# Set-up phase of the narrow path reworked: transposed x staged in the WV buffers, first loads split over two queues, late s products and work order rearranged

A Trainium2 kernel in raw Bass, reviewed for correctness before it was run.

## The reference

~~~python
import numpy as np
import jax
import jax.numpy as jnp
def _softmax(x, axis=-1):
    return jax.nn.softmax(x, axis=axis)
def _gelu(x):
    return jax.nn.gelu(x, approximate=True)
def _silu(x):
    return jax.nn.silu(x)
def _sigmoid(x):
    return jax.nn.sigmoid(x)
def _layernorm(x, axis=-1, eps=1e-5):
    m = jnp.mean(x, axis=axis, keepdims=True)
    v = jnp.var(x, axis=axis, keepdims=True)
    return (x - m) / jnp.sqrt(v + eps)
def _scatter_add(tgt, idx, src, axis=0):
    return tgt.at[idx].add(src)
def _segment_sum(src, seg, n):
    return jax.ops.segment_sum(src, seg, n)
kernel_name = 'mk_adj_resnorm_d1_adj_256_312fcc'
def setup_inputs(seed: int = 0):
    np.random.seed(seed)
    _w = jnp.asarray
    def _rec_inputs():
        import jax
        import jax.numpy as jnp
        _gk = jax.random.key(seed)
        x = -0.0005207 + 1.001 * jax.random.normal(jax.random.fold_in(_gk, 1), (8192, 256), jnp.float32)
        _w = (1.0 + jnp.arange(8192, dtype=jnp.float32)) ** -0.5
        _w = _w / _w.mean()
        _pij = jnp.clip(0.00390625 * _w[:, None] * _w[None, :], 0.0, 1.0)
        _a = jax.random.uniform(jax.random.fold_in(_gk, 2), (8192, 8192)) < _pij
        adj = _a.astype(jnp.int32)
        return x, adj
    x, adj = _rec_inputs()
    def _L0_gnn_setup():
        import jax, jax.numpy as jnp
        import numpy as np
        N_NODES = 8192
        IN_F = 256
        OUT_F = 256
        ALPHA = 0.2
        key = jax.random.key(seed)
        k1, k2, k3, k4 = jax.random.split(key, 4)
        X = jax.random.normal(k1, (N_NODES, IN_F), dtype=jnp.float32)
        A = jax.random.randint(k2, (N_NODES, N_NODES), 0, 2, dtype=jnp.int32)
        W = jax.random.normal(k3, (OUT_F, IN_F), dtype=jnp.float32) * (1.0 / np.sqrt(IN_F))
        r = jax.random.normal(k4, (2 * OUT_F, 1), dtype=jnp.float32)
        return {'X': X, 'A': A, 'W': W, 'r': r}
    _L0_gnn_all = _L0_gnn_setup()
    _L0_gnn_in = {k: v for k, v in _L0_gnn_all.items() if k in ('W', 'r', )}
    del _L0_gnn_all
    return {
        "x": x,
        "adj": adj,
        "L0_gnn_W": _L0_gnn_in["W"],
        "L0_gnn_r": _L0_gnn_in["r"],
    }
def reference(x, adj, L0_gnn_W, L0_gnn_r):
    import jax
    import jax.numpy as jnp
    def _L0_gnn_ref(X, A, W, r):
        import jax, jax.numpy as jnp
        import numpy as np
        N_NODES = 8192
        IN_F = 256
        OUT_F = 256
        ALPHA = 0.2
        Wh = X @ W.T
        F_out = Wh.shape[-1]
        r_src = r[:F_out, 0]
        r_dst = r[F_out:, 0]
        s_i = Wh @ r_src
        s_j = Wh @ r_dst
        e = s_i[:, None] + s_j[None, :]
        e = jnp.where(e >= 0, e, ALPHA * e)
        e = jnp.where(A == 0, -jnp.inf, e)
        attention = jax.nn.softmax(e, axis=1)
        output = attention @ Wh
        return jax.nn.gelu(output, approximate=False)
    x = _layernorm(x + _L0_gnn_ref(x, adj, L0_gnn_W, L0_gnn_r), axis=-1)
    return x
_drawn_inputs = setup_inputs
def setup_inputs(seed=0):
    import zlib
    import numpy as np
    out = dict(_drawn_inputs(seed))
    spreads = {}
    factors = {}
    for name, (base, spread) in spreads.items():
        noise = np.random.default_rng([zlib.crc32(name.encode()), seed]).standard_normal(out[name].shape)
        drawn = base * np.exp(spread * noise) if base else spread * noise
        out[name] = jnp.asarray(drawn.astype(out[name].dtype))
    for name, factor in factors.items():
        out[name] = (out[name] * factor).astype(out[name].dtype)
    return out
~~~

## The kernel before

This version passed the check below.

Parts that the change does not touch are left out, as marked.

~~~python
import concourse.bass as bass
from concourse import mybir
from contextlib import ExitStack
F32 = mybir.dt.float32
I32 = mybir.dt.int32
ALU = mybir.AluOpType
ACT = mybir.ActivationFunctionType
AX = mybir.AxisListType
P = 128
ALPHA = 0.2
EPS = 1e-5
REDUCE_MAX = bass.bass_isa.ReduceOp.max
BANK = 512
BF16 = mybir.dt.bfloat16
U8 = mybir.dt.uint8
F32R = mybir.dt.float32r
U32 = mybir.dt.uint32
LEVEL = 54.0
MAX_SPREAD = 120.0
MAX_S = 100.0
MAX_WH = 1e9
GATE = 255.0
def narrow_path(nc, sems, x, adj, W, r, out, w_rows, taken, s_done):
    N, FIN = x.shape
    FOUT = W.shape[0]
    NC = N // P
    NB = N // BANK
    NAH = NB // 2
    RT = BANK // P
    PC = 8
    CP = NC // PC
    GP = CP // 2
    GB = GP * PC
    KT = FIN // P
    OT = FOUT // P
    HC = FOUT + 2
    ctx = ExitStack()
    with ctx:
        def sb(name, shape, dt=F32):
            return ctx.enter_context(nc.sbuf_tensor(name, shape, dt))
        def sem(name):
            return sems.enter_context(nc.semaphore(name))
# ... lines 43 to 46 left out
        Pw = [sb(f"Pw{i}", [P, 2, BANK]) for i in range(4)]
        S = sb("S", [P, NC, 2])
        V = sb("V", [P, NC])
        X = sb("X", [P, NC])
        Rc = sb("Rc", [P, NC])
        Rt = w_in[0:NC, 0, 0:P]
        size = sb("size", [P, NC // 2])
        sizes = sb("sizes", [P, 1])
        e_M = sb("e_M", [P, 1])
        red = sb("red", [P, 2])
        top = sb("top", [P, 1])
        neg_M = sb("neg_M", [P, 1])
        shift = sb("shift", [P, 1])
        fits = sb("fits", [P, 4])
        s_i_cut = sb("s_i_cut", [P, NC])
        WV_hi = sb("WV_hi", [P, NC, HC], F32R)
        WV_lo = sb("WV_lo", [P, NC, FOUT], F32R)
        adj_in = sb("adj_in", [P, 2, 16, 256], BF16)
        gates = sb("gates", [P, 2, 16, 256], U8)
        gatesT = sb("gatesT", [P, 2, BANK], U32)
        R_row = sb("R_row", [P, 2, BANK])
        P_hi = sb("P_hi", [P, 2, 2, BANK], F32R)
# ... lines 69 to 79 left out
        moments = sb("moments", [P, RT, 2])
        var_e = sb("var_e", [P, RT])
        rstd = sb("rstd", [P, RT])
        n_mean = sb("n_mean", [P, RT])
        bias = sb("bias", [P, RT])
        acc = [ctx.enter_context(nc.psum_tensor(f"acc{i}", [P, RT, BANK], F32)) for i in range(2)]
        xT_hi = P_hi[:, 1]
        xT_hi_read = P_hi[:].bitcast(F32)[:, 1]
        xT_lo = P_hi[:, 0]
        w_hi = P_lo[:, 0, :, 0:HC]
        w_hi_read = P_lo[:].bitcast(F32)[:, 0, :, 0:HC]
        w_lo = P_lo[:, 1, :, 0:HC]
        ps_w = [acc[0][:, 2, :], acc[0][:, 3, :]]
        ps_votes = acc[0][0:1, 0, HC:HC + 2]
        ps_xT = [acc[0][:, 0, :], acc[0][:, 1, :]]
        ps_wh = [half[:, :, 0:FOUT + 2] for half in (acc[1][:, 0:2], acc[1][:, 2:4], acc[0][:, 2:4])]
        ones = y[0:32, 0, 0:P]
        spread = y[0:32, 2:4, :].rearrange("p u (g n) -> p (u g) n", n=32)
        ps_s = [acc[0][:, j, 0:4] for j in range(2)]
        ps_row = acc[0][:, 0, :]
        ps_Rt = acc[0][0:NC, 1, 0:P]
        zeros = R_row[:, 0, 0:2 * P]
        gate_of = gatesT[:].bitcast(U8).rearrange("p b (i r) -> p b r i", r=4)
        hi_read = P_hi[:].bitcast(F32)
        WV_hi_read = WV_hi[:].bitcast(F32)
        s_w = sem("w_loaded")
        s_r = sem("r_loaded")
        s_warm = sem("zeros_ready")
        s_const = sem("const_ready")
        s_wT = sem("w_transposed")
        s_wTc = sem("w_copied")
        s_wl = sem("w_lo_ready")
        s_wr = sem("w_r_product")
        s_x = [sem(f"x_loaded{b}") for b in range(4)]
        s_xT = sem("x_transposed")
        s_xTc = sem("x_hi_ready")
        s_xTl = sem("x_lo_ready")
        s_wh = sem("wh_product")
        s_v = sem("v_ready")
        s_hi0 = sem("wv_hi_ready")
# ... lines 120 to 125 left out
        s_rcut = sem("row_cut")
        s_R0 = sem("first_row_ready")
        s_fit = sem("fit_step")
        s_vh = sem("v_hi_ready")
        s_vl = sem("v_lo_ready")
        s_s = sem("s_copied")
        s_red = sem("local_maxima")
        s_top = sem("global_maxima")
        s_dve = sem("vector_step")
        s_cut = sem("s_i_cut_ready")
        s_flag = sem("flag_ready")
        s_X = sem("x_factors_ready")
        s_Rc = sem("r_columns_ready")
# ... lines 139 to 165 left out
        s_o = sem("out_ready")
        s_st = sem("out_stored")
        x_m = x.rearrange("(a n q e) f -> n a q (e f)", a=4, n=NC // 4, q=32, e=4)
        x_t = x.rearrange("(a u g p s r) f -> a s r u g p f", a=4, u=RT, g=4, p=32, s=2, r=2)
        out_t = out.rearrange("(a u g p s r) f -> a s r u g p f", a=4, u=RT, g=4, p=32, s=2, r=2)
        adj_p = adj.rearrange("(a g p s r) (aj c f) -> a s r c aj p g f", a=4, g=16, p=32, s=2, r=2, aj=4, c=PC)
        def applies(eng, body):
            body()
            eng.wait_ge(s_flag, 1)
        def on_sync(sp):
            sp.sem_inc(s_st, 1)
            sp.dma_start(w_in[:], W.rearrange("(t p) k -> p t k", p=P)).then_inc(s_w, 16)
            sp.dma_start(r_in[:], r.rearrange("(u p) a -> p (u a)", p=P),
                         allow_slow_non_contiguous=True).then_inc(s_r, 16)
            for n in range(NC // 4):
                if n >= 4:
                    sp.wait_ge(s_xT, 2 * (n - 4) + 2)
                for a in range(4):
                    sp.dma_start(x_in[n % 4][32 * a:32 * a + 32].rearrange("p s f -> p (s f)"),
                                 x_m[n, a]).then_inc(s_x[n % 4], 16)
            sp.wait_ge(s_Rtc, 1)
            rows = w_rows.rearrange("(a b) (g p) -> (b g) a p", a=4, p=32)
            sp.dma_start(rows, Rt.rearrange("k (a p) -> k a p", a=4)).then_inc(s_Rst, 16)
            sp.wait_ge(s_Rst, 16)
# ... lines 190 to 219 left out
        NP = NC // 2
        def on_gpsimd(pool):
            def load(ah, r_, cp, i):
                for a in range(4):
                    pool.dma_start(adj_in[32 * a:32 * a + 32, i], adj_p[ah // 2, ah % 2, r_, 2 * cp + i, a]).then_inc(s_adj[i], 16)
            nc.gpsimd.memset(ident[:], 0.0).then_inc(s_const, 1)
            pool.wait_ge(s_const, 1)
            nc.gpsimd.affine_select(out=ident[:], in_=ident[:], compare_op=ALU.not_equal, fill=1.0,
# ... lines 228 to 241 left out
            def main():
                def residual(ah, r_, e):
                    pool.wait_ge(s_g, 4 * e + 12)
                    for u in range(RT):
                        pool.dma_start(y[:, u, :], x_t[ah // 2, ah % 2, r_, u], accum_op=ALU.add).then_inc(s_y, 16)
                def mean(e):
                    pool.wait_ge(s_sum, RT * e + RT)
                    nc.gpsimd.tensor_tensor(n_mean[:], sums[:], consts[:, 2, :], ALU.mult).then_inc(s_mean, 1)
                def scale_bias(e):
                    pool.wait_ge(s_sq, RT * e + RT)
                    nc.gpsimd.tensor_tensor(var[:], squares[:], consts[:, 3, :], ALU.mult).then_inc(s_pool, 1)
                    pool.wait_ge(s_pool, 3 * e + 1)
                    nc.gpsimd.tensor_tensor(var_e[:], var[:], consts[:, 1, :], ALU.add).then_inc(s_pool, 1)
                    pool.wait_ge(s_pool, 3 * e + 2)
                    nc.gpsimd.tensor_tensor(rstd[:], var_e[:], consts[:, 0, :], ALU.pow).then_inc(s_pool, 1)
                    pool.wait_ge(s_pool, 3 * e + 3)
                    nc.gpsimd.tensor_tensor(bias[:], n_mean[:], rstd[:], ALU.mult).then_inc(s_bias, 1)
                def block_loads(ah, r_, first=0, before=True):
                    t = 2 * ah + r_
                    for c in range(first, PC):
# ... lines 262 to 276 left out
                pool.wait_ge(s_top, 1)
                nc.gpsimd.tensor_scalar(fits[:, 0:1], top[:], red[:, 1:2], MAX_SPREAD, ALU.add, ALU.is_le).then_inc(s_fit, 1)
                nc.gpsimd.tensor_scalar(fits[:, 1:2], top[:], MAX_S, None, ALU.is_le).then_inc(s_fit, 1)
                nc.gpsimd.tensor_scalar(fits[:, 2:3], red[:, 1:2], MAX_S, None, ALU.is_le).then_inc(s_fit, 1)
                nc.gpsimd.tensor_scalar(fits[:, 3:4], sizes[:], e_M[:], MAX_WH, ALU.mult, ALU.is_le).then_inc(s_fit, 1)
                pool.wait_ge(s_fit, 4)
# ... lines 283 to 285 left out
                    nc.gpsimd.tensor_tensor(fits[:, 2 + q:3 + q], fits[:, 0:1], fits[:, 1:2], ALU.mult).then_inc(s_fit, 1)
                pool.wait_ge(s_lastvar, 1)
                nc.gpsimd.tensor_tensor(rstd[:], var_e[:], consts[:, 0, :], ALU.pow).then_inc(s_lastrs, 1)
            applies(pool, main)
            pool.drain().then_inc(s_done, 1)
        def on_scalar(act):
            act.sem_inc(s_g, 2 * RT)
            for k in range(KT):
                act.wait_ge(s_wT, k + 1)
                nc.scalar.copy(w_hi[:, k, 0:FOUT], ps_w[k][:, 0:FOUT]).then_inc(s_wTc, 1)
            def copy_x(j):
                act.wait_ge(s_xT, j + 1)
                nc.scalar.copy(xT_hi[:, j % 2, :], ps_xT[j % 2]).then_inc(s_xTc, 1)
            def high_part(j):
                act.wait_ge(s_wh, j + 1)
                nc.scalar.activation(V[:, 2 * j:2 * j + 2], ps_wh[j % 3][:, :, FOUT + 1], ACT.Exp,
                                     scale=ALPHA).then_inc(s_v, 1)
                act.wait_ge(s_v, j + 1)
                for r_ in range(2):
                    k = 2 * j + r_
                    nc.scalar.activation(WV_hi[:, k, 0:FOUT], ps_wh[j % 3][:, r_, 0:FOUT], ACT.Copy,
                                         scale=V[:, k:k + 1]).then_inc(s_hi0, 1)
            def gate(i, u):
                nc.scalar.activation(gates[:, i, 4 * u:4 * u + 4, :], adj_in[:, i, 4 * u:4 * u + 4, :], ACT.Abs,
                                     scale=GATE).then_inc(s_gate, 1)
            def late_high_part(k):
                nc.scalar.activation(WV_hi[:, k, 0:FOUT], ps_wh[(k // 2) % 3][:, k % 2, 0:FOUT], ACT.Copy,
                                     scale=V[:, k:k + 1]).then_inc(s_hi0, 1)
            copy_x(0)
            act.wait_ge(s_wr, 1)
            nc.scalar.copy(w_hi[:, :, FOUT:HC],
                           acc[1][:, 3, 0:2 * KT].rearrange("p (k c) -> p k c", c=2)).then_inc(s_wTc, 1)
            copy_x(1)
            for j in range(NP - 2):
                if j < NP - 3:
                    high_part(j)
                    copy_x(j + 2)
                else:
                    copy_x(NP - 1)
                    high_part(j)
                if j >= 8 and j % 2 == 0 and j < 24:
                    if j == 8:
                        act.wait_ge(s_adj[0], 64)
                    if j == 16:
                        act.wait_ge(s_adj[1], 64)
                    gate((j - 8) // 8, (j - 8) // 2 % GP)
            act.wait_ge(s_v, NP - 2)
            nc.scalar.copy(WV_hi[:, 0:NC - 4, FOUT], V[:, 0:NC - 4]).then_inc(s_vh, 1)
            act.wait_ge(s_s, NP)
            nc.scalar.activation(V[:, NC - 4:NC], S[:, NC - 4:NC, 1], ACT.Exp, scale=ALPHA).then_inc(s_v, 1)
            act.wait_ge(s_v, NP - 1)
            nc.scalar.copy(WV_hi[:, NC - 4:NC, FOUT], V[:, NC - 4:NC]).then_inc(s_vh, 1)
            act.wait_ge(s_dve, 2)
            nc.scalar.activation(X[:], S[:, :, 1], ACT.Exp, bias=shift[:], scale=1.0 - ALPHA).then_inc(s_X, 1)
            act.wait_ge(s_rcut, 1)
            nc.scalar.activation(R_row[:, 0, :], R_row[:, 0, :], ACT.Exp, bias=shift[:], scale=ALPHA - 1.0).then_inc(s_R0, 1)
            act.wait_ge(s_cut, 1)
            nc.scalar.activation(Rc[:].rearrange("p (r m) -> p m r", r=4),
                                 s_i_cut[:].rearrange("p (m r) -> p m r", r=4),
                                 ACT.Exp, bias=shift[:], scale=ALPHA - 1.0).then_inc(s_Rc, 1)
            act.wait_ge(s_wh, NP - 1)
            late_high_part(NC - 4)
            late_high_part(NC - 3)
            act.wait_ge(s_Rt, 1)
            nc.scalar.copy(Rt, ps_Rt).then_inc(s_Rtc, 1)
            def main():
                def gelu(e, r_, u):
# ... lines 353 to 367 left out
                def scaled(e, r_, u):
                    if u == 0:
                        act.wait_ge(s_bias, e + 1)
                    nc.scalar.activation(y[:, u, :], y[:, u, :], ACT.Identity, scale=rstd[:, u:u + 1],
                                         bias=bias[:, u:u + 1]).then_inc(s_o, 1)
                steps = {1: gelu, 3: row_sums, 5: row_squares, 7: scaled}
                def row_block(ah, r_, before=True, last=False, sizes_from=None):
                    t = 2 * ah + r_
                    for c in range(PC):
                        ahead = not (last and c == PC - 1) and (before or c > 0)
                        if ahead:
                            act.wait_ge(s_adj[1 - c % 2], 64 * (PC // 2 * t + c // 2) + 64 * (1 + c % 2))
                            act.wait_ge(s_mask, PC * t + c)
                        for u in range(GP):
                            G = GB * t + GP * c + u
                            if ahead:
                                gate(1 - c % 2, u)
                            act.wait_ge(s_p, G + 1)
                            act.wait_ge(s_free, G + 1)
                            if not before and c == 0 and u == 0:
                                act.wait_ge(s_wh, NP)
                            nc.scalar.copy(P_hi[:, u % 2], Pw[u][:]).then_inc(s_hi, 1)
                            if not before and c == 0 and u < 2:
                                late_high_part(NC - 2 + u)
                            if before and c in steps:
                                steps[c](t - 1, 1 - r_, u)
                            if sizes_from is not None and (c > 0 if before is False else c % 2 == 0):
                                n = sizes_from + (4 * c + u - 4 if before is False else 2 * c + u)
                                if n < NC // 2 and (before or n < 20):
                                    wh_size(n)
                def wh_size(n):
                    if n == NC // 2 - 2:
                        act.wait_ge(s_hi0, NC)
                    act.wait_ge(s_size, n)
                    nc.scalar.activation(unread[:], WV_hi_read[:, 2 * n:2 * n + 2, 0:FOUT], ACT.Abs,
                                         accum_out=size[:, n:n + 1]).then_inc(s_size, 1)
                row_block(0, 0, before=False, sizes_from=0)
                row_block(0, 1, sizes_from=20)
                act.wait_ge(s_size, NC // 2)
                nc.scalar.activation(size[:], size[:], ACT.Identity, accum_out=sizes[:]).then_inc(s_size, 1)
                nc.scalar.activation(e_M[:], top[:], ACT.Exp, scale=-ALPHA).then_inc(s_size, 1)
                with act.Fori(1, NAH - 1) as ah:
                    for r_ in range(2):
                        row_block(ah, r_)
# ... lines 412 to 419 left out
        def on_vector(dve):
# ... lines 421 to 424 left out
                                    gates[:, i].bitcast(U32).rearrange("p g (b n) -> p g b n", n=32)).then_inc(s_mask, 1)
            def copy_s(j):
                dve.wait_ge(s_hi0, 2 * j + 2)
                nc.vector.tensor_copy(S[:, 2 * j:2 * j + 2, :], ps_wh[j % 3][:, :, FOUT:FOUT + 2]).then_inc(s_s, 1)
            def copy_late_s(j):
                dve.wait_ge(s_s2, j - (NP - 2) + 1)
                nc.vector.tensor_copy(S[:, 2 * j:2 * j + 2, :], ps_s[j % 2].rearrange("p (r c) -> p r c", c=2)).then_inc(s_s, 1)
            def low_part_of(k):
                dve.wait_ge(s_hi0, k + 1)
                nc.vector.scalar_tensor_tensor(out=WV_lo[:, k, :], in0=ps_wh[(k // 2) % 3][:, k % 2, 0:FOUT],
                                               scalar=V[:, k:k + 1], in1=WV_hi_read[:, k, 0:FOUT],
                                               op0=ALU.mult, op1=ALU.subtract).then_inc(s_lo0, 1)
            def x_low(j):
                dve.wait_ge(s_xTc, j + 1)
                nc.vector.tensor_tensor(xT_lo[:, j % 2, :], ps_xT[j % 2], xT_hi_read[:, j % 2, :],
                                        ALU.subtract).then_inc(s_xTl, 1)
            for k in range(KT):
                dve.wait_ge(s_wTc, k + 1)
                nc.vector.tensor_tensor(w_lo[:, k, 0:FOUT], ps_w[k][:, 0:FOUT], w_hi_read[:, k, 0:FOUT],
                                        ALU.subtract).then_inc(s_wl, 1)
            x_low(0)
            dve.wait_ge(s_wTc, KT + 1)
            nc.vector.tensor_tensor(w_lo[:, :, FOUT:HC], acc[1][:, 3, 0:2 * KT].rearrange("p (k c) -> p k c", c=2),
                                    w_hi_read[:, :, FOUT:HC], ALU.subtract).then_inc(s_wl, 1)
            x_low(1)
            for j in range(NP - 3):
                low_part_of(2 * j)
                low_part_of(2 * j + 1)
                copy_s(j)
                x_low(j + 2)
                if j == 18:
                    transpose_piece(0, 0)
            x_low(NP - 1)
            copy_late_s(NP - 2)
            dve.wait_ge(s_s, NP - 2)
            row_s = S[0:32, :, 0].rearrange("p (g e) -> p g e", e=4)[:, :, 0:1]
            nc.vector.tensor_tensor(spread, ident[0:32, 0:32].unsqueeze(1).to_broadcast([32, 16, 32]),
                                    row_s.to_broadcast([32, 16, 32]), ALU.mult).then_inc(s_dg, 1)
            copy_s(NP - 3)
            copy_late_s(NP - 1)
            dve.wait_ge(s_s, NP)
            nc.vector.tensor_reduce(red[:, 0:1], S[:, :, 1], AX.X, ALU.max).then_inc(s_red, 1)
            nc.vector.tensor_reduce(red[:, 1:2], S[:, :, 1], AX.X, ALU.min, negate=True).then_inc(s_red, 1)
            low_part_of(2 * (NP - 3))
            low_part_of(2 * (NP - 3) + 1)
            dve.wait_ge(s_top, 1)
            nc.vector.tensor_scalar(neg_M[:], top[:, 0:1], -1.0, None, ALU.mult).then_inc(s_dve, 1)
            nc.vector.tensor_scalar(shift[:], top[:, 0:1], -1.0, LEVEL, ALU.mult, ALU.add).then_inc(s_dve, 1)
            dve.wait_ge(s_dve, 2)
            dve.wait_ge(s_row, 1)
            nc.vector.tensor_scalar(R_row[:, 0, :], ps_row, neg_M[:], None, ALU.max).then_inc(s_rcut, 1)
            nc.vector.tensor_scalar(s_i_cut[:], S[:, :, 0], neg_M[:], None, ALU.max).then_inc(s_cut, 1)
            dve.wait_ge(s_vh, 1)
            nc.vector.tensor_tensor(WV_hi[:, 0:NC - 4, FOUT + 1], V[:, 0:NC - 4], WV_hi_read[:, 0:NC - 4, FOUT],
                                    ALU.subtract).then_inc(s_vl, 1)
            dve.wait_ge(s_X, 1)
            def late_part(n):
                if 1 <= n <= 4:
                    low_part_of(NC - 5 + n)
                if n == 5:
                    dve.wait_ge(s_vh, 2)
                    nc.vector.tensor_tensor(WV_hi[:, NC - 4:NC, FOUT + 1], V[:, NC - 4:NC],
                                            WV_hi_read[:, NC - 4:NC, FOUT], ALU.subtract).then_inc(s_vl, 1)
            def main():
                def weights(n, r_, cp, i, u, first):
# ... lines 490 to 497 left out
                def low_part(G, u):
                    dve.wait_ge(s_hi, G + 1)
                    dve.wait_ge(s_free, G + 1)
                    nc.vector.tensor_tensor(P_lo[:, u % 2], Pw[u][:], hi_read[:, u % 2],
                                            ALU.subtract).then_inc(s_lo, 1)
                def piece(ah, r_, cp, i, first=False, den_of=None, late=False):
                    t = 2 * ah + r_
                    n = PC * t + 2 * cp + i
# ... lines 506 to 510 left out
                    for u in range(GP):
                        weights(n, r_, cp, i, u, first)
                        if first and u == 1:
                            dve.wait_ge(s_wh, NP)
                        if u > 0:
                            low_part(GP * n + (u - 1), u - 1)
                        if late and u == 1:
                            late_part(2 * cp + i)
                        if den_of is not None and u == 1:
                            dve.wait_ge(s_free, GB * den_of + GB + 2)
                            nc.vector.tensor_reduce(den[:], acc[1 - r_][:, :, FOUT:HC], AX.X, ALU.add).then_inc(s_den, 1)
                        if den_of is not None and u == 2:
                            dve.wait_ge(s_den, den_of + 1)
                            nc.vector.reciprocal(rden[:], den[:]).then_inc(s_rden, 1)
                def row_block(ah, r_, before=True):
                    t = 2 * ah + r_
                    e = t - 1 if before else None
# ... lines 528 to 544 left out
                dve.wait_ge(s_free, GB * NB + 2)
                nc.vector.tensor_reduce(den[:], acc[1][:, :, FOUT:HC], AX.X, ALU.add).then_inc(s_den, 1)
                dve.wait_ge(s_den, NB)
                nc.vector.reciprocal(rden[:], den[:]).then_inc(s_rden, 1)
                dve.wait_ge(s_vote, 1)
                nc.vector.tensor_scalar(taken[0:1, 0:1], ps_votes[:, 0:1], P - 0.5, None, ALU.is_ge).then_inc(s_flag, 1)
                dve.wait_ge(s_xr, 16 * RT)
                for u in range(RT):
                    dve.wait_ge(s_g, RT * (NB + 1) + u + 1)
                    nc.vector.tensor_tensor(y[:, u, :], y[:, u, :], x_res[:, u, :], ALU.add).then_inc(s_lasty, 1)
                    dve.wait_ge(s_lasty, u + 1)
                    nc.vector.bn_stats(stats[:, u, :], y[:, u, :]).then_inc(s_lastbn, 1)
                    dve.wait_ge(s_lastbn, u + 1)
                    nc.vector.bn_aggr(moments[:, u, :], stats[:, u, :]).then_inc(s_lastmv, 1)
                dve.wait_ge(s_lastmv, RT)
                nc.vector.tensor_scalar(var_e[:], moments[:, :, 1], EPS, None, ALU.add).then_inc(s_lastvar, 1)
                dve.wait_ge(s_lastrs, 1)
                nc.vector.scalar_tensor_tensor(out=bias[:], in0=moments[:, :, 0], scalar=-1.0, in1=rstd[:],
                                               op0=ALU.mult, op1=ALU.mult).then_inc(s_bias, 1)
                dve.wait_ge(s_bias, NB)
                for u in range(RT // 2, RT):
                    nc.vector.tensor_scalar(y[:, u, :], y[:, u, :], rstd[:, u:u + 1], bias[:, u:u + 1],
                                            ALU.mult, ALU.add).then_inc(s_lasto, 1)
            applies(dve, main)
            dve.drain().then_inc(s_done, 1)
        def on_tensor(pe):
            pe.sem_inc(s_free, 2)
            pe.wait_ge(s_warm, 1)
            for _ in range(4):
                nc.tensor.matmul(acc[1][:, 3, 0:2 * P], zeros[:, 0:P], zeros, start=True, stop=True)
            pe.wait_ge(s_w, 16)
            pe.wait_ge(s_const, 2)
            for k in range(KT):
                for t in range(OT):
                    last = nc.tensor.transpose(ps_w[k][:, bass.ts(t, P)], w_in[:, t, bass.ts(k, P)], ident[:])
                last.then_inc(s_wT, 1)
            def transpose_x(j):
                n = j // 2
                pe.wait_ge(s_x[n % 4], 64 * (n // 4 + 1))
                for r_ in range(2):
                    for k in range(KT):
                        last = nc.tensor.transpose(ps_xT[j % 2][:, bass.ts(KT * r_ + k, P)],
                                                   x_in[n % 4][:, j % 2, bass.ts(KT * r_ + k, P)], ident[:])
                last.then_inc(s_xT, 1)
            def wh_product(j):
                pe.wait_ge(s_xTc, j + 1)
                if j == 0:
                    pe.wait_ge(s_wTc, KT + 1)
                    pe.wait_ge(s_wl, KT + 1)
                if j >= 3:
                    pe.wait_ge(s_s, j - 2)
                for r_ in range(2):
                    for k in range(KT):
                        nc.tensor.matmul(ps_wh[j % 3][:, r_, :], xT_hi[:, j % 2, bass.ts(KT * r_ + k, P)],
                                         w_hi[:, k, :], start=(k == 0), stop=False)
                        nc.tensor.matmul(ps_wh[j % 3][:, r_, :], xT_hi[:, j % 2, bass.ts(KT * r_ + k, P)],
                                         w_lo[:, k, :], start=False, stop=False)
                pe.wait_ge(s_xTl, j + 1)
                for r_ in range(2):
                    for k in range(KT):
                        last = nc.tensor.matmul(ps_wh[j % 3][:, r_, :], xT_lo[:, j % 2, bass.ts(KT * r_ + k, P)],
                                                w_hi[:, k, :], start=False, stop=(k == KT - 1))
                last.then_inc(s_wh, 1)
            transpose_x(0)
            pe.wait_ge(s_r, 16)
            for k in range(KT):
                for t in range(OT):
                    last = nc.tensor.matmul(acc[1][:, 3, 2 * k:2 * k + 2], w_in[:, t, bass.ts(k, P)],
                                            r_in[:].rearrange("p (s t) -> p t s", t=OT)[:, t, :],
                                            start=(t == 0), stop=(t == OT - 1))
            last.then_inc(s_wr, 1)
            transpose_x(1)
            for j in range(NP - 2):
                wh_product(j)
                transpose_x(j + 2)
            def three_products(target, j, r_, columns):
                for k in range(KT):
                    nc.tensor.matmul(target, xT_hi[:, j % 2, bass.ts(KT * r_ + k, P)], w_hi[:, k, columns],
                                     start=(k == 0), stop=False)
                    nc.tensor.matmul(target, xT_hi[:, j % 2, bass.ts(KT * r_ + k, P)], w_lo[:, k, columns],
                                     start=False, stop=False)
                    last = nc.tensor.matmul(target, xT_lo[:, j % 2, bass.ts(KT * r_ + k, P)], w_hi[:, k, columns],
                                            start=False, stop=(k == KT - 1))
                return last
            def s_product(j):
                pe.wait_ge(s_xTl, j + 1)
                for r_ in range(2):
                    last = three_products(ps_s[j % 2][:, 2 * r_:2 * r_ + 2], j, r_, slice(FOUT, HC))
                last.then_inc(s_s2, 1)
            def late_product(j, r_):
                return three_products(ps_wh[j % 3][:, r_, 0:FOUT], j, r_, slice(0, FOUT))
            s_product(NP - 2)
            s_product(NP - 1)
            pe.wait_ge(s_dg, 1)
            pe.wait_ge(s_const, 3)
            nc.tensor.matmul(ps_row, ones, spread.rearrange("p g n -> p (g n)"), start=True, stop=True).then_inc(s_row, 1)
            late_product(NP - 2, 0)
            late_product(NP - 2, 1).then_inc(s_wh, 1)
            late_product(NP - 1, 0)
            late_product(NP - 1, 1).then_inc(s_wh, 1)
            pe.wait_ge(s_Rc, 1)
            nc.tensor.transpose(ps_Rt, Rc[:], ident[:]).then_inc(s_Rt, 1)
            def main():
                pe.wait_ge(s_vl, 1)
                pe.wait_ge(s_Rtc, 1)
                def piece(ah, r_, c, first=False, final=False):
                    for u in range(GP):
                        G = GB * (2 * ah + r_) + GP * c + u
# ... lines 653 to 669 left out
                with pe.Fori(0, NAH) as ah:
                    for r_ in range(2):
                        pe.wait_ge(s_g, 8 * ah + (4 * r_ + 4))
                        piece(ah, r_, 0, first=True)
                        with pe.Fori(1, PC - 1) as c:
                            piece(ah, r_, c)
                        pe.wait_ge(s_lo0, NC)
                        pe.wait_ge(s_vl, 2)
                        piece(ah, r_, PC - 1, final=True)
                pe.wait_ge(s_fit, 7)
                pe.wait_ge(s_g, RT * (NB + 1))
                nc.tensor.matmul(ps_votes, fits[:, 2:3], fits[:, 2:4], start=True, stop=True).then_inc(s_vote, 1)
            applies(pe, main)
            pe.drain().then_inc(s_done, 1)
        return on_sync, on_gpsimd, on_scalar, on_vector, on_tensor
def general_path(nc, sems, x, adj, W, r, out, taken, s_done):
    N, FIN = x.shape
    FOUT = W.shape[0]
    NT = N // P
    KT = FIN // P
    OT = FOUT // P
    GRP = BANK // P
    NG = NT // GRP
    ctx = ExitStack()
    with ctx:
        def sb(name, shape, dt=F32):
            return ctx.enter_context(nc.sbuf_tensor("g_" + name, shape, dt))
        def pb(name, shape):
            return ctx.enter_context(nc.psum_tensor("g_" + name, shape, F32))
        def sem(name):
            return sems.enter_context(nc.semaphore("g_" + name))
# ... lines 701 to 708 left out
        S = sb("S", [P, NT, 2])
# ... lines 710 to 712 left out
        A = sb("A", [P, N], I32)
        E = sb("E", [P, N])
        row_max = sb("row_max", [P, 3])
        ET = sb("ET", [P, 2, BANK])
# ... lines 717 to 761 left out
        def on_sync(sp):
            def body():
# ... lines 764 to 766 left out
                sp.dma_start(r_in[:], r.rearrange("(u p) a -> p (u a)", p=P),
                             allow_slow_non_contiguous=True).then_inc(s_w, 16)
                with sp.Fori(0, NT) as t:
                    sp.wait_ge(s_xT, t + 1)
                    sp.dma_start(x_in[:], x[bass.ts(t, P), :]).then_inc(s_x, 16)
                with sp.Fori(0, NT) as t:
                    sp.wait_ge(s_pm, t + 1)
                    sp.dma_start(A[:], adj[bass.ts(t, P), :]).then_inc(s_adj, 16)
                    sp.wait_ge(s_o, t + 1)
                    sp.dma_start(xres[:], x[bass.ts(t, P), :]).then_inc(s_xr, 16)
                    sp.wait_ge(s_o, t + 1 + 1)
                    sp.dma_start(out[bass.ts(t, P), :], o[:]).then_inc(s_st, 16)
                sp.wait_ge(s_st, 16 * NT + 1)
            branch(sp, body)
        def on_gpsimd(pool):
            def body():
                nc.gpsimd.memset(ident[:], 0.0).then_inc(s_const, 1)
                nc.gpsimd.memset(ones[:], 1.0).then_inc(s_const, 1)
                nc.gpsimd.memset(expo[:], -0.5).then_inc(s_const, 1)
# ... lines 786 to 793 left out
        def on_scalar(act):
            def body():
                for count in (s_whc, s_row_ok, s_cp,):
                    act.sem_inc(count, 1)
                for g in range(KT):
                    act.wait_ge(s_wT, g + 1)
                    nc.scalar.copy(w_ext[:, g, 0:FOUT], ps_t[g % 2][:, 0:FOUT]).then_inc(s_wTc, 1)
                act.wait_ge(s_wr, 1)
                nc.scalar.copy(w_ext[:, :, FOUT:FOUT + 2],
                               ps_a[:, 0:2 * KT].rearrange("p (k c) -> p k c", c=2)).then_inc(s_ext, 1)
                with act.Fori(0, NT) as t:
                    act.wait_ge(s_xT, t + 1 + 1)
                    nc.scalar.copy(xT[:], ps_t[0][:, 0:FIN].rearrange("p (k m) -> p k m", m=P)).then_inc(s_xTc, 1)
                    act.wait_ge(s_wh, t + 1)
                    nc.scalar.copy(Wh[:, t, 0:FOUT], ps_a[:, 0:FOUT])
                    nc.scalar.copy(S[:, t, :], ps_a[:, FOUT:FOUT + 2]).then_inc(s_whc, 1)
                with act.Fori(0, NT) as t:
                    act.wait_ge(s_bc, t + 1 + 1)
                    nc.scalar.copy(s_row[:, bass.ts(t, P)], ps_b[:, 0:P]).then_inc(s_row_ok, 1)
                with act.Fori(0, NT) as t:
                    act.wait_ge(s_lg, t + 1)
                    nc.scalar.activation(E[:], E[:], ACT.Exp).then_inc(s_exp, 1)
                    for g in range(NG):
                        act.wait_ge(s_tr, NG * t + (g + 1) + 1)
                        if g >= 2:
                            act.wait_ge(s_mm, NG * t + (g - 1))
                        nc.scalar.copy(ET[:, g % 2, :], ps_t[g % 2][:]).then_inc(s_cp, 1)
                    act.wait_ge(s_h, t + 1 + 1)
                    nc.scalar.activation(y[:], h[:], ACT.Gelu).then_inc(s_g, 1)
            branch(act, body)
        def on_vector(dve):
            def body():
                for count in (s_pm, s_h, s_o,):
                    dve.sem_inc(count, 1)
                with dve.Fori(0, NT) as t:
                    dve.wait_ge(s_const, 5)
                    dve.wait_ge(s_whc, NT + 1)
                    dve.wait_ge(s_bc, t + 1)
                    nc.vector.tensor_scalar(diag[:], ident[:], S[:, t, 1:2], None, ALU.mult).then_inc(s_dg, 1)
                dve.wait_ge(s_row_ok, NT + 1)
                nc.vector.tensor_reduce(s_min[:], s_row[:], AX.X, ALU.min).then_inc(s_dve, 1)
                dve.wait_ge(s_dve, 1)
                with dve.Fori(0, NT) as t:
                    STEPS = 14
# ... lines 838 to 930 left out
def layer(nc, x, adj, W, r, out):
    w_rows = nc.dram_tensor("w_rows", (x.shape[0] // BANK, BANK), F32).ap()
    with ExitStack() as sems, nc.sbuf_tensor("taken", [1, 1], I32) as taken:
        s_done = sems.enter_context(nc.semaphore("narrow_part_over"))
# ... lines 935 to 957 left out
def kernel(**inputs):
# ... lines 959 to 964 left out
    for name in ("x", "adj", "L0_gnn_W", "L0_gnn_r"):
        a = np.ascontiguousarray(inputs[name])
        arrays[f"in_{name}"] = a
        args.append(nc.dram_tensor(f"in_{name}", a.shape, mb.dt.from_np(a.dtype), kind="ExternalInput").ap())
    out = nc.dram_tensor("out", inputs["x"].shape, mb.dt.float32, kind="ExternalOutput").ap()
# ... lines 970 to 973 left out
~~~

## The change

The set-up phase, which turns x into Wh and the attention scores, should run with fewer stalls. Each transposed x pair gets its own place inside the still unused WV_hi and WV_lo rows, so the transposes can run up to three pairs ahead and P_hi is free for the main loop at once. The r load and half of the first x tile move to the ScalarE queue, and the W·r product comes before the first x transpose. The last score products use a compact four-column operand `wr`, and filler transposes keep TensorE busy until the main loop.

~~~diff
--- before.py
+++ after.py
@@ -49,8 +49,9 @@
         V = sb("V", [P, NC])
         X = sb("X", [P, NC])
         Rc = sb("Rc", [P, NC])
         Rt = w_in[0:NC, 0, 0:P]
+        s_low = sb("s_low", [P, 2, 2])
         size = sb("size", [P, NC // 2])
         sizes = sb("sizes", [P, 1])
         e_M = sb("e_M", [P, 1])
         red = sb("red", [P, 2])
@@ -58,8 +59,9 @@
         neg_M = sb("neg_M", [P, 1])
         shift = sb("shift", [P, 1])
         fits = sb("fits", [P, 4])
         s_i_cut = sb("s_i_cut", [P, NC])
+        wr = sb("wr", [P, KT, 4], F32R)
         WV_hi = sb("WV_hi", [P, NC, HC], F32R)
         WV_lo = sb("WV_lo", [P, NC, FOUT], F32R)
         adj_in = sb("adj_in", [P, 2, 16, 256], BF16)
         gates = sb("gates", [P, 2, 16, 256], U8)
@@ -82,11 +84,12 @@
         rstd = sb("rstd", [P, RT])
         n_mean = sb("n_mean", [P, RT])
         bias = sb("bias", [P, RT])
         acc = [ctx.enter_context(nc.psum_tensor(f"acc{i}", [P, RT, BANK], F32)) for i in range(2)]
-        xT_hi = P_hi[:, 1]
-        xT_hi_read = P_hi[:].bitcast(F32)[:, 1]
-        xT_lo = P_hi[:, 0]
+        WV_hi_read = WV_hi[:].bitcast(F32)
+        xT_hi = [WV_hi[:, 2 * j:2 * j + 2, :].rearrange("p k c -> p (k c)")[:, 0:BANK] for j in range(NC // 2)]
+        xT_hi_read = [WV_hi_read[:, 2 * j:2 * j + 2, :].rearrange("p k c -> p (k c)")[:, 0:BANK] for j in range(NC // 2)]
+        xT_lo = [WV_lo[:, 2 * j:2 * j + 2, :].rearrange("p k c -> p (k c)") for j in range(NC // 2)]
         w_hi = P_lo[:, 0, :, 0:HC]
         w_hi_read = P_lo[:].bitcast(F32)[:, 0, :, 0:HC]
         w_lo = P_lo[:, 1, :, 0:HC]
         ps_w = [acc[0][:, 2, :], acc[0][:, 3, :]]
@@ -94,23 +97,23 @@
         ps_xT = [acc[0][:, 0, :], acc[0][:, 1, :]]
         ps_wh = [half[:, :, 0:FOUT + 2] for half in (acc[1][:, 0:2], acc[1][:, 2:4], acc[0][:, 2:4])]
         ones = y[0:32, 0, 0:P]
         spread = y[0:32, 2:4, :].rearrange("p u (g n) -> p (u g) n", n=32)
-        ps_s = [acc[0][:, j, 0:4] for j in range(2)]
+        ps_s = [acc[0][:, j, 0:8].rearrange("p (r c) -> p r c", c=4) for j in range(2)]
         ps_row = acc[0][:, 0, :]
         ps_Rt = acc[0][0:NC, 1, 0:P]
         zeros = R_row[:, 0, 0:2 * P]
         gate_of = gatesT[:].bitcast(U8).rearrange("p b (i r) -> p b r i", r=4)
         hi_read = P_hi[:].bitcast(F32)
-        WV_hi_read = WV_hi[:].bitcast(F32)
         s_w = sem("w_loaded")
         s_r = sem("r_loaded")
         s_warm = sem("zeros_ready")
         s_const = sem("const_ready")
         s_wT = sem("w_transposed")
         s_wTc = sem("w_copied")
         s_wl = sem("w_lo_ready")
         s_wr = sem("w_r_product")
+        s_wrc = sem("w_r_columns_ready")
         s_x = [sem(f"x_loaded{b}") for b in range(4)]
         s_xT = sem("x_transposed")
         s_xTc = sem("x_hi_ready")
         s_xTl = sem("x_lo_ready")
@@ -128,8 +131,9 @@
         s_fit = sem("fit_step")
         s_vh = sem("v_hi_ready")
         s_vl = sem("v_lo_ready")
         s_s = sem("s_copied")
+        s_sl = sem("s_low_copied")
         s_red = sem("local_maxima")
         s_top = sem("global_maxima")
         s_dve = sem("vector_step")
         s_cut = sem("s_i_cut_ready")
@@ -168,20 +172,22 @@
         x_m = x.rearrange("(a n q e) f -> n a q (e f)", a=4, n=NC // 4, q=32, e=4)
         x_t = x.rearrange("(a u g p s r) f -> a s r u g p f", a=4, u=RT, g=4, p=32, s=2, r=2)
         out_t = out.rearrange("(a u g p s r) f -> a s r u g p f", a=4, u=RT, g=4, p=32, s=2, r=2)
         adj_p = adj.rearrange("(a g p s r) (aj c f) -> a s r c aj p g f", a=4, g=16, p=32, s=2, r=2, aj=4, c=PC)
+        def x_behind(j):
+            if j == 8:
+                return [10, 11]
+            return [j + 2] if j < 8 else [j + 3] if j + 3 < NC // 2 else []
         def applies(eng, body):
             body()
             eng.wait_ge(s_flag, 1)
         def on_sync(sp):
             sp.sem_inc(s_st, 1)
             sp.dma_start(w_in[:], W.rearrange("(t p) k -> p t k", p=P)).then_inc(s_w, 16)
-            sp.dma_start(r_in[:], r.rearrange("(u p) a -> p (u a)", p=P),
-                         allow_slow_non_contiguous=True).then_inc(s_r, 16)
             for n in range(NC // 4):
                 if n >= 4:
                     sp.wait_ge(s_xT, 2 * (n - 4) + 2)
-                for a in range(4):
+                for a in range(2 if n == 0 else 4):
                     sp.dma_start(x_in[n % 4][32 * a:32 * a + 32].rearrange("p s f -> p (s f)"),
                                  x_m[n, a]).then_inc(s_x[n % 4], 16)
             sp.wait_ge(s_Rtc, 1)
             rows = w_rows.rearrange("(a b) (g p) -> (b g) a p", a=4, p=32)
@@ -288,15 +294,19 @@
                 nc.gpsimd.tensor_tensor(rstd[:], var_e[:], consts[:, 0, :], ALU.pow).then_inc(s_lastrs, 1)
             applies(pool, main)
             pool.drain().then_inc(s_done, 1)
         def on_scalar(act):
+            act.dma_start(r_in[:], r.rearrange("(u p) a -> p (u a)", p=P),
+                          allow_slow_non_contiguous=True).then_inc(s_r, 16)
+            for a in range(2, 4):
+                act.dma_start(x_in[0][32 * a:32 * a + 32].rearrange("p s f -> p (s f)"), x_m[0, a]).then_inc(s_x[0], 16)
             act.sem_inc(s_g, 2 * RT)
             for k in range(KT):
                 act.wait_ge(s_wT, k + 1)
                 nc.scalar.copy(w_hi[:, k, 0:FOUT], ps_w[k][:, 0:FOUT]).then_inc(s_wTc, 1)
             def copy_x(j):
                 act.wait_ge(s_xT, j + 1)
-                nc.scalar.copy(xT_hi[:, j % 2, :], ps_xT[j % 2]).then_inc(s_xTc, 1)
+                nc.scalar.copy(xT_hi[j], ps_xT[j % 2]).then_inc(s_xTc, 1)
             def high_part(j):
                 act.wait_ge(s_wh, j + 1)
                 nc.scalar.activation(V[:, 2 * j:2 * j + 2], ps_wh[j % 3][:, :, FOUT + 1], ACT.Exp,
                                      scale=ALPHA).then_inc(s_v, 1)
@@ -310,20 +320,20 @@
                                      scale=GATE).then_inc(s_gate, 1)
             def late_high_part(k):
                 nc.scalar.activation(WV_hi[:, k, 0:FOUT], ps_wh[(k // 2) % 3][:, k % 2, 0:FOUT], ACT.Copy,
                                      scale=V[:, k:k + 1]).then_inc(s_hi0, 1)
-            copy_x(0)
             act.wait_ge(s_wr, 1)
             nc.scalar.copy(w_hi[:, :, FOUT:HC],
                            acc[1][:, 3, 0:2 * KT].rearrange("p (k c) -> p k c", c=2)).then_inc(s_wTc, 1)
+            copy_x(0)
             copy_x(1)
             for j in range(NP - 2):
-                if j < NP - 3:
-                    high_part(j)
-                    copy_x(j + 2)
-                else:
-                    copy_x(NP - 1)
-                    high_part(j)
+                high_part(j)
+                for m in x_behind(j):
+                    copy_x(m)
+                if j == 2:
+                    act.wait_ge(s_wTc, KT + 1)
+                    nc.scalar.copy(wr[:, :, 0:2], w_hi_read[:, :, FOUT:HC]).then_inc(s_wrc, 1)
                 if j >= 8 and j % 2 == 0 and j < 24:
                     if j == 8:
                         act.wait_ge(s_adj[0], 64)
                     if j == 16:
@@ -333,9 +343,8 @@
             nc.scalar.copy(WV_hi[:, 0:NC - 4, FOUT], V[:, 0:NC - 4]).then_inc(s_vh, 1)
             act.wait_ge(s_s, NP)
             nc.scalar.activation(V[:, NC - 4:NC], S[:, NC - 4:NC, 1], ACT.Exp, scale=ALPHA).then_inc(s_v, 1)
             act.wait_ge(s_v, NP - 1)
-            nc.scalar.copy(WV_hi[:, NC - 4:NC, FOUT], V[:, NC - 4:NC]).then_inc(s_vh, 1)
             act.wait_ge(s_dve, 2)
             nc.scalar.activation(X[:], S[:, :, 1], ACT.Exp, bias=shift[:], scale=1.0 - ALPHA).then_inc(s_X, 1)
             act.wait_ge(s_rcut, 1)
             nc.scalar.activation(R_row[:, 0, :], R_row[:, 0, :], ACT.Exp, bias=shift[:], scale=ALPHA - 1.0).then_inc(s_R0, 1)
@@ -370,9 +379,9 @@
                         act.wait_ge(s_bias, e + 1)
                     nc.scalar.activation(y[:, u, :], y[:, u, :], ACT.Identity, scale=rstd[:, u:u + 1],
                                          bias=bias[:, u:u + 1]).then_inc(s_o, 1)
                 steps = {1: gelu, 3: row_sums, 5: row_squares, 7: scaled}
-                def row_block(ah, r_, before=True, last=False, sizes_from=None):
+                def row_block(ah, r_, before=True, last=False, second=False):
                     t = 2 * ah + r_
                     for c in range(PC):
                         ahead = not (last and c == PC - 1) and (before or c > 0)
                         if ahead:
@@ -383,27 +392,30 @@
                             if ahead:
                                 gate(1 - c % 2, u)
                             act.wait_ge(s_p, G + 1)
                             act.wait_ge(s_free, G + 1)
-                            if not before and c == 0 and u == 0:
-                                act.wait_ge(s_wh, NP)
                             nc.scalar.copy(P_hi[:, u % 2], Pw[u][:]).then_inc(s_hi, 1)
                             if not before and c == 0 and u < 2:
+                                if u == 0:
+                                    act.wait_ge(s_wh, NP)
                                 late_high_part(NC - 2 + u)
+                            if not before and c == 0 and u == 2:
+                                act.wait_ge(s_hi0, NC)
+                                nc.scalar.copy(WV_hi[:, NC - 4:NC, FOUT], V[:, NC - 4:NC]).then_inc(s_vh, 1)
                             if before and c in steps:
                                 steps[c](t - 1, 1 - r_, u)
-                            if sizes_from is not None and (c > 0 if before is False else c % 2 == 0):
-                                n = sizes_from + (4 * c + u - 4 if before is False else 2 * c + u)
-                                if n < NC // 2 and (before or n < 20):
-                                    wh_size(n)
+                            if not before and c > 0 and u > 0:
+                                wh_size(3 * c + u - 4)
+                            if second and c in (2, 4, 6) and 2 * c + u < 15:
+                                wh_size(17 + 2 * c + u)
                 def wh_size(n):
                     if n == NC // 2 - 2:
                         act.wait_ge(s_hi0, NC)
                     act.wait_ge(s_size, n)
                     nc.scalar.activation(unread[:], WV_hi_read[:, 2 * n:2 * n + 2, 0:FOUT], ACT.Abs,
                                          accum_out=size[:, n:n + 1]).then_inc(s_size, 1)
-                row_block(0, 0, before=False, sizes_from=0)
-                row_block(0, 1, sizes_from=20)
+                row_block(0, 0, before=False)
+                row_block(0, 1, second=True)
                 act.wait_ge(s_size, NC // 2)
                 nc.scalar.activation(size[:], size[:], ACT.Identity, accum_out=sizes[:]).then_inc(s_size, 1)
                 nc.scalar.activation(e_M[:], top[:], ACT.Exp, scale=-ALPHA).then_inc(s_size, 1)
                 with act.Fori(1, NAH - 1) as ah:
@@ -427,35 +439,40 @@
                 dve.wait_ge(s_hi0, 2 * j + 2)
                 nc.vector.tensor_copy(S[:, 2 * j:2 * j + 2, :], ps_wh[j % 3][:, :, FOUT:FOUT + 2]).then_inc(s_s, 1)
             def copy_late_s(j):
                 dve.wait_ge(s_s2, j - (NP - 2) + 1)
-                nc.vector.tensor_copy(S[:, 2 * j:2 * j + 2, :], ps_s[j % 2].rearrange("p (r c) -> p r c", c=2)).then_inc(s_s, 1)
+                nc.vector.tensor_copy(s_low[:], ps_s[j % 2][:, :, 2:4]).then_inc(s_sl, 1)
+                dve.wait_ge(s_sl, j - (NP - 2) + 1)
+                nc.vector.tensor_tensor(S[:, 2 * j:2 * j + 2, :], ps_s[j % 2][:, :, 0:2], s_low[:], ALU.add).then_inc(s_s, 1)
             def low_part_of(k):
                 dve.wait_ge(s_hi0, k + 1)
                 nc.vector.scalar_tensor_tensor(out=WV_lo[:, k, :], in0=ps_wh[(k // 2) % 3][:, k % 2, 0:FOUT],
                                                scalar=V[:, k:k + 1], in1=WV_hi_read[:, k, 0:FOUT],
                                                op0=ALU.mult, op1=ALU.subtract).then_inc(s_lo0, 1)
             def x_low(j):
                 dve.wait_ge(s_xTc, j + 1)
-                nc.vector.tensor_tensor(xT_lo[:, j % 2, :], ps_xT[j % 2], xT_hi_read[:, j % 2, :],
+                nc.vector.tensor_tensor(xT_lo[j], ps_xT[j % 2], xT_hi_read[j],
                                         ALU.subtract).then_inc(s_xTl, 1)
             for k in range(KT):
                 dve.wait_ge(s_wTc, k + 1)
                 nc.vector.tensor_tensor(w_lo[:, k, 0:FOUT], ps_w[k][:, 0:FOUT], w_hi_read[:, k, 0:FOUT],
                                         ALU.subtract).then_inc(s_wl, 1)
-            x_low(0)
             dve.wait_ge(s_wTc, KT + 1)
             nc.vector.tensor_tensor(w_lo[:, :, FOUT:HC], acc[1][:, 3, 0:2 * KT].rearrange("p (k c) -> p k c", c=2),
                                     w_hi_read[:, :, FOUT:HC], ALU.subtract).then_inc(s_wl, 1)
+            x_low(0)
             x_low(1)
             for j in range(NP - 3):
                 low_part_of(2 * j)
                 low_part_of(2 * j + 1)
                 copy_s(j)
-                x_low(j + 2)
+                for m in x_behind(j):
+                    x_low(m)
+                if j == 2:
+                    dve.wait_ge(s_wl, KT + 1)
+                    nc.vector.tensor_copy(wr[:, :, 2:4], P_lo[:].bitcast(F32)[:, 1, :, FOUT:HC]).then_inc(s_wrc, 1)
                 if j == 18:
                     transpose_piece(0, 0)
-            x_low(NP - 1)
             copy_late_s(NP - 2)
             dve.wait_ge(s_s, NP - 2)
             row_s = S[0:32, :, 0].rearrange("p (g e) -> p g e", e=4)[:, :, 0:1]
             nc.vector.tensor_tensor(spread, ident[0:32, 0:32].unsqueeze(1).to_broadcast([32, 16, 32]),
@@ -569,9 +586,9 @@
             dve.drain().then_inc(s_done, 1)
         def on_tensor(pe):
             pe.sem_inc(s_free, 2)
             pe.wait_ge(s_warm, 1)
-            for _ in range(4):
+            for _ in range(3):
                 nc.tensor.matmul(acc[1][:, 3, 0:2 * P], zeros[:, 0:P], zeros, start=True, stop=True)
             pe.wait_ge(s_w, 16)
             pe.wait_ge(s_const, 2)
             for k in range(KT):
@@ -580,8 +597,10 @@
                 last.then_inc(s_wT, 1)
             def transpose_x(j):
                 n = j // 2
                 pe.wait_ge(s_x[n % 4], 64 * (n // 4 + 1))
+                if j >= 2:
+                    pe.wait_ge(s_xTl, j - 1)
                 for r_ in range(2):
                     for k in range(KT):
                         last = nc.tensor.transpose(ps_xT[j % 2][:, bass.ts(KT * r_ + k, P)],
                                                    x_in[n % 4][:, j % 2, bass.ts(KT * r_ + k, P)], ident[:])
@@ -589,51 +608,59 @@
             def wh_product(j):
                 pe.wait_ge(s_xTc, j + 1)
                 if j == 0:
                     pe.wait_ge(s_wTc, KT + 1)
-                    pe.wait_ge(s_wl, KT + 1)
                 if j >= 3:
                     pe.wait_ge(s_s, j - 2)
                 for r_ in range(2):
                     for k in range(KT):
-                        nc.tensor.matmul(ps_wh[j % 3][:, r_, :], xT_hi[:, j % 2, bass.ts(KT * r_ + k, P)],
+                        nc.tensor.matmul(ps_wh[j % 3][:, r_, :], xT_hi[j][:, bass.ts(KT * r_ + k, P)],
                                          w_hi[:, k, :], start=(k == 0), stop=False)
-                        nc.tensor.matmul(ps_wh[j % 3][:, r_, :], xT_hi[:, j % 2, bass.ts(KT * r_ + k, P)],
+                if j == 0:
+                    pe.wait_ge(s_wl, KT + 1)
+                for r_ in range(2):
+                    for k in range(KT):
+                        nc.tensor.matmul(ps_wh[j % 3][:, r_, :], xT_hi[j][:, bass.ts(KT * r_ + k, P)],
                                          w_lo[:, k, :], start=False, stop=False)
                 pe.wait_ge(s_xTl, j + 1)
                 for r_ in range(2):
                     for k in range(KT):
-                        last = nc.tensor.matmul(ps_wh[j % 3][:, r_, :], xT_lo[:, j % 2, bass.ts(KT * r_ + k, P)],
+                        last = nc.tensor.matmul(ps_wh[j % 3][:, r_, :], xT_lo[j][:, bass.ts(KT * r_ + k, P)],
                                                 w_hi[:, k, :], start=False, stop=(k == KT - 1))
                 last.then_inc(s_wh, 1)
-            transpose_x(0)
             pe.wait_ge(s_r, 16)
             for k in range(KT):
                 for t in range(OT):
                     last = nc.tensor.matmul(acc[1][:, 3, 2 * k:2 * k + 2], w_in[:, t, bass.ts(k, P)],
                                             r_in[:].rearrange("p (s t) -> p t s", t=OT)[:, t, :],
                                             start=(t == 0), stop=(t == OT - 1))
             last.then_inc(s_wr, 1)
+            transpose_x(0)
             transpose_x(1)
             for j in range(NP - 2):
                 wh_product(j)
-                transpose_x(j + 2)
-            def three_products(target, j, r_, columns):
+                for m in x_behind(j):
+                    transpose_x(m)
+            def s_product(j):
+                pe.wait_ge(s_xTl, j + 1)
+                pe.wait_ge(s_wrc, 2)
+                for r_ in range(2):
+                    for k in range(KT):
+                        nc.tensor.matmul(ps_s[j % 2][:, r_, :], xT_hi[j][:, bass.ts(KT * r_ + k, P)], wr[:, k, :],
+                                         start=(k == 0), stop=False)
+                        last = nc.tensor.matmul(ps_s[j % 2][:, r_, 0:2], xT_lo[j][:, bass.ts(KT * r_ + k, P)],
+                                                wr[:, k, 0:2], start=False, stop=(k == KT - 1))
+                last.then_inc(s_s2, 1)
+            def late_product(j, r_):
+                target = ps_wh[j % 3][:, r_, 0:FOUT]
                 for k in range(KT):
-                    nc.tensor.matmul(target, xT_hi[:, j % 2, bass.ts(KT * r_ + k, P)], w_hi[:, k, columns],
+                    nc.tensor.matmul(target, xT_hi[j][:, bass.ts(KT * r_ + k, P)], w_hi[:, k, 0:FOUT],
                                      start=(k == 0), stop=False)
-                    nc.tensor.matmul(target, xT_hi[:, j % 2, bass.ts(KT * r_ + k, P)], w_lo[:, k, columns],
+                    nc.tensor.matmul(target, xT_hi[j][:, bass.ts(KT * r_ + k, P)], w_lo[:, k, 0:FOUT],
                                      start=False, stop=False)
-                    last = nc.tensor.matmul(target, xT_lo[:, j % 2, bass.ts(KT * r_ + k, P)], w_hi[:, k, columns],
+                    last = nc.tensor.matmul(target, xT_lo[j][:, bass.ts(KT * r_ + k, P)], w_hi[:, k, 0:FOUT],
                                             start=False, stop=(k == KT - 1))
                 return last
-            def s_product(j):
-                pe.wait_ge(s_xTl, j + 1)
-                for r_ in range(2):
-                    last = three_products(ps_s[j % 2][:, 2 * r_:2 * r_ + 2], j, r_, slice(FOUT, HC))
-                last.then_inc(s_s2, 1)
-            def late_product(j, r_):
-                return three_products(ps_wh[j % 3][:, r_, 0:FOUT], j, r_, slice(0, FOUT))
             s_product(NP - 2)
             s_product(NP - 1)
             pe.wait_ge(s_dg, 1)
             pe.wait_ge(s_const, 3)
@@ -641,8 +668,11 @@
             late_product(NP - 2, 0)
             late_product(NP - 2, 1).then_inc(s_wh, 1)
             late_product(NP - 1, 0)
             late_product(NP - 1, 1).then_inc(s_wh, 1)
+            pe.wait_ge(s_lo0, 2 * (NP - 2))
+            for _ in range(12):
+                nc.tensor.transpose(acc[0][:, 2, 0:P], ident[:], ident[:])
             pe.wait_ge(s_Rc, 1)
             nc.tensor.transpose(ps_Rt, Rc[:], ident[:]).then_inc(s_Rt, 1)
             def main():
                 pe.wait_ge(s_vl, 1)
~~~

## The check

The check is the build for the chip, then a run in the instruction-level simulator with its race detector on. The run must end, and the outputs must be finite and agree with the reference within bounds. The ways it can end:

A. it passes
B. a data race: two accesses to the same memory (SBUF, PSUM or DRAM) that nothing orders, a PSUM bank conflict among them
C. a semaphore race: a wait that different increments can meet, or an increment or clear that is not ordered with a wait and can change what the wait sees
D. deadlock or hang: instructions wait on each other for ever, whether the build finds the cycle, the simulator stops, or the run times out
E. NaN or inf turns up in an output or on the way
F. wrong values: finite, but they differ from the reference by more than the check allows
G. a read of memory that was never written or still holds another tile's data, or an access out of bounds
H. the build refuses the kernel: no space, an operand or instruction that the hardware rules do not allow, or a check of the builder such as low-precision accumulation
I. the chip stops the program with an error

## The review, before the run

Sizes: NC = 64, NP = 32, KT = 2, FOUT = 256, HC = 258.

**Staging x inside WV (largest risk).** `xT_hi[j]` covers flat columns 0..511 of the 516 in WV_hi rows 2j and 2j+1. It therefore overlaps both rows' values and column FOUT of the even row.
- `high_part(j)` overwrites it after `act.wait_ge(s_wh, j + 1)`. `wh_product(j)` increments `s_wh` only after waiting for `s_xTl` at j + 1, so both TensorE's reads and VectorE's read in `x_low(j)` are over.
- `low_part_of(2j)` overwrites `xT_lo[j]` after `s_hi0`, which follows `s_wh`.
- Pairs 30 and 31 stay live until the late products. `late_high_part(60)` waits for `s_wh` 31, and `late_high_part(62)` waits for 32.
- The early FOUT copy covers rows 0..59 only. The copy for rows 60..63 moved behind `s_wh` 32 and `s_hi0` 64 (60 + 4 increments). VectorE's FOUT+1 write for those rows waits for `s_vh` 2.

**P_hi and P_lo.** P_hi no longer holds x, so its copy may precede the `s_wh` wait. P_lo still holds w until the late products finish, and VectorE keeps `dve.wait_ge(s_wh, NP)` before its first low part.

**ps_xT banks.** `pe.wait_ge(s_xTl, j - 1)` means `x_low(j-2)` has finished, and that waited for `copy_x(j-2)`. Both readers are therefore done with the bank.

**Order of pairs.** `x_behind` yields 2..9, then 10 and 11, then 12..31 at j = 28, each once and in the same order on three engines. At j = 8, `transpose_x(11)` needs `s_xTl` 10, supplied at VectorE's j = 7. `transpose_x(12)` needs 11, supplied at j = 8. `transpose_x(31)` needs 30, supplied at j = 26. No cycle appears.

**Loads.** `s_x[0]` receives 2·16 from SP and 2·16 from ScalarE, and TensorE waits for 64, so every increment is needed. The n = 4 load waits for `s_xT` 2, so its increments cannot mix with the first set.

**wh_product order.** The w_lo products now form their own loop. The two rows use different banks, so the second `start` does not clear the first group's bits. Bank 3 of acc[1], holding W·r, is next written by `wh_product(1)`, after `s_wl` 3 and `s_wTc` 3.

**Late scores.** `wr` has two writers, and TensorE waits for `s_wrc` 2. Each ps_s row takes four columns of one bank. Row 0 completes before row 1's `start` clears the bits, and the Trainium skill page "PSUM — Partial Sum Buffer" says that clears bits, not data. The sum is hi·hi + lo·hi in columns 0:2 and hi·lo in 2:4; `copy_late_s` adds the halves, so the same three terms remain. `s_low` is reused for pair 31 after `dve.wait_ge(s_s, NP - 2)`; 29 + 1 = 30 increments prove that its earlier reader has finished. `ps_row` reuses bank 0 only after `s_dg`, which follows that same wait.

**Filler transposes.** They write acc[0] bank 2, last used by pair 29. `s_lo0` 60 requires `low_part_of(58)` and `(59)`, and `copy_s(29)` comes before both. No one reads the filler. VectorE reaches count 60 without needing `s_Rc` or `s_Rt`, so there is no deadlock.

**Size sums.** The first block gives n = 3c + u − 4 = 0..20. The second gives 17 + 2c + u = 21..31. That is 32 in order, each once, and n = 30 still waits for `s_hi0` 64.

**`s_vh` 2 moved into main.** ScalarE reaches it at c = 0, u = 2, which needs `s_p` 3 and `s_free` 3. VectorE wants it in piece 5 and TensorE wants `s_vl` 2 before the last piece, both later.

**Shapes and space.** The rearranged WV views merge contiguous dimensions, and F32R operands are written through F32R views. The new tensors take 48 bytes per partition. Two more semaphores are needed.

**Least trusted place:** `s_product` sets `stop=True` only on columns 0:2 of a group that started on 0:4. The hardware ignores the flag, so only a strict group check in the builder or simulator could object. Next is SBUF space, whose full total is not visible.

Chances: A 0.83, B 0.05, C 0.01, D 0.03, E 0.01, F 0.02, G 0.01, H 0.04, I 0.00.

Forecast: A

## The result

The version passed the check. It also gave the right result on a Trainium2 chip.

## Why

The version passed the check and gave the right result on a chip. No run leaves out a wait, so every slip below is read from the code and not run.

**x inside WV.** `xT_hi[j]` takes the first 512 of 516 flat columns in WV_hi rows 2j and 2j+1. That is all 258 columns of the even row and columns 0..253 of the odd one. `high_part(j)` overwrites columns 0..255 of both rows after `act.wait_ge(s_wh, j + 1)`. The increment comes from the last product of `wh_product(j)`, which follows `pe.wait_ge(s_xTl, j + 1)`. By then TensorE has read both parts and VectorE has read the high part.

**Pairs 30 and 31.** These stay live until the late products. Columns FOUT and FOUT+1 of rows 60 and 62 lie inside the staged x. The old FOUT copy for rows 60..63 sat before any wait for the late products. Left there, it would have overwritten a column of x that TensorE could still be reading, with nothing to order the two. The change moves it behind `act.wait_ge(s_wh, NP)` and `act.wait_ge(s_hi0, NC)`. The count reaches 64 as 2·30 from `high_part` and 4 from `late_high_part`. VectorE's write of FOUT+1 waits for `s_vh` 2, which that copy supplies.

**Three pairs ahead, two banks.** From j = 9 the transpose after `wh_product(j)` is pair j + 3, which uses the bank of pair j + 1. `wh_product(j)` itself proves only `s_xTl` j + 1, that is, pairs 0..j. The added `pe.wait_ge(s_xTl, j - 1)` inside `transpose_x` asks pair j + 3 for j + 2 increments, so pair j + 1 has been read. Without it the bank could be rewritten under `copy_x` or `x_low`. The wait makes no cycle: pair 11 needs 10 increments, which VectorE has given after its j = 7, and that trip needs `wh_product(7)` and `transpose_x(9)`, both earlier in TensorE's order. VectorE's loop ends at j = 28, where `x_behind` yields 31, so the old trailing `x_low(NP - 1)` is rightly gone.

**Late scores.** The hi·lo part sits in columns 2:4 of ps_s and is copied to `s_low` before the add. Adding both PSUM slices in one instruction would lose one of them on a chip: the Trainium skill page "PSUM — Partial Sum Buffer" says a VectorE instruction reads a second PSUM tensor input as zeros. `s_low` is reused only after `dve.wait_ge(s_s, NP - 2)`, met by 29 `copy_s` and one `copy_late_s`. `wr` has two writers, one increment each, and `pe.wait_ge(s_wrc, 2)` needs both. That wait also orders ScalarE's read of `w_hi` before VectorE reuses P_lo, through the late products and `dve.wait_ge(s_wh, NP)`.

**Fillers.** The twelve transposes write acc[0] bank 2, which holds the first row of Wh pair 29. `pe.wait_ge(s_lo0, 2 * (NP - 2))` puts them after `low_part_of(58)` and `low_part_of(59)`; `copy_s(NP - 3)` and the high part come earlier still.

**Loads.** For the first tile, `s_x[0]` now gets 32 from each of two queues. The wait for 64 needs all four transfers, and the next load into that buffer waits for `s_xT` 2.

The pass shows that the builder and simulator accepted the narrower group ending with `stop=True` and that the new buffers fit. It does not show how close any pair of accesses came, whether each wait is needed, or whether the change made the kernel faster.

## On a chip

The simulator's pass left open whether the chip would treat the score group, started on four columns and ended on two, in the same way; the PSUM skill page says the ending flag has no observable effect on trn2. The right result on the chip agrees with that, but no time on the chip is shown.

## The review in hindsight

The forecast was right. The step that decided it was following each staged pair to its last reader: "`high_part(j)` overwrites it after `act.wait_ge(s_wh, j + 1)`", and then seeing that pairs 30 and 31 live longer and that the FOUT copy had moved for that reason. The bank count for `transpose_x` and the order of pairs were worked with numbers and hold.

The overlap was stated too narrowly: "both rows' values and column FOUT of the even row". The 512 columns also take FOUT+1 of the even row and stop at column 253 of the odd row. Nothing turned on it, because the FOUT+1 writes follow `s_vh`, and the review quoted that wait for the late rows.

At least one pair was not traced: ScalarE's read of `w_hi` into `wr` against VectorE's later low part in P_lo. It is ordered through `s_wrc` and `s_wh`. The place of least trust, the narrower `stop=True`, was accepted, and the 0.04 on a refusal was reasonable.

## What to carry to other kernels

When scratch data moves into a buffer that is filled later, work out the exact columns it covers and follow every writer of those columns, small side columns included, to a wait that proves the last scratch reader is done. When a pipeline goes one step deeper over the same number of banks, the old wait may prove one trip too few; count what it proves and add the difference. Give each of the last items, which live longer than the loop's, its own check. On VectorE, bring one of two PSUM tensor inputs to SBUF before combining them in one instruction.
